# A change to a kernel

A Trainium2 kernel in raw Bass for eight cores. Each change is traced through the code before it is run; then its result is given, and at the end why.

## The inputs

From the reference program:

~~~python
kernel_name = 'mk_prb_d1_jaxref_1024_598236'
def setup_inputs(seed: int = 0):
    np.random.seed(seed)
    _w = jnp.asarray
    def _L0_attn_setup():
        import jax, jax.numpy as jnp
        import numpy as np
        D = 1024
        key = jax.random.key(seed)
        ks = jax.random.split(key, 7)
        s = D ** (-0.5)
        return {'x': jax.random.normal(ks[0], (8, 2048, D), dtype=jnp.float32), 'Wq': jax.random.normal(ks[1], (D, D), dtype=jnp.float32) * s, 'bq': jax.random.normal(ks[2], (D,), dtype=jnp.float32) * 0.01, 'Wk': jax.random.normal(ks[3], (D, D), dtype=jnp.float32) * s, 'bk': jax.random.normal(ks[4], (D,), dtype=jnp.float32) * 0.01, 'Wv': jax.random.normal(ks[5], (D, D), dtype=jnp.float32) * s, 'bv': jax.random.normal(ks[6], (D,), dtype=jnp.float32) * 0.01}
    _L0_attn_in = _L0_attn_setup()
    def _L0_ffn_setup():
        import jax, jax.numpy as jnp
        import numpy as np
        B, S, H, E = (2, 8192, 1024, 8)
        SCALE = 0.5
        key = jax.random.key(seed)
        k1, k2 = jax.random.split(key)
        x = jax.random.normal(k1, (B, S, H), dtype=jnp.float32)
        gate_w = jax.random.normal(k2, (E, H), dtype=jnp.float32) * 0.02
        coeff = SCALE * (1.0 + 0.05 * jnp.arange(E, dtype=jnp.float32))
        expert_w = coeff[:, None, None] * jnp.eye(H, dtype=jnp.float32)
        return {'x': x, 'gate_w': gate_w, 'expert_w': expert_w}
    _L0_ffn_in = _L0_ffn_setup()
    _d = {
        "L0_attn_x": _L0_attn_in["x"],
        "L0_attn_Wq": _L0_attn_in["Wq"],
        "L0_attn_bq": _L0_attn_in["bq"],
        "L0_attn_Wk": _L0_attn_in["Wk"],
        "L0_attn_bk": _L0_attn_in["bk"],
        "L0_attn_Wv": _L0_attn_in["Wv"],
        "L0_attn_bv": _L0_attn_in["bv"],
        "L0_ffn_gate_w": _L0_ffn_in["gate_w"],
        "L0_ffn_expert_w": _L0_ffn_in["expert_w"],
    }
    _x0 = _d["L0_attn_x"]
    _d["L0_attn_x"] = jax.random.normal(jax.random.fold_in(jax.random.key(seed), 1), (8, 4096, 1024), dtype=_x0.dtype)
    del _x0
    return _d
~~~

## The kernel

This version passes the check below. Parts that the changes do not touch are left out, as marked.

~~~python
import contextlib
import numpy as np
import ml_dtypes
import concourse.bass as bass
import concourse.mybir as mybir
from concourse.bass_utils import run_bass_kernel_spmd
F32 = mybir.dt.float32
BF16 = mybir.dt.bfloat16
U32 = mybir.dt.uint32
U8 = mybir.dt.uint8
Act = mybir.ActivationFunctionType
Alu = mybir.AluOpType
AX = mybir.AxisListType.X
S = 4096
D = 1024
E = 8
NT = S // 128
NB = S // 256
NP = 16 * NB
LEAD = 20
NX = 39
C0 = 104
R0 = 90
ROUTE_AT = {R0 + s: k for k, s in enumerate((0, 2, 3, 4, 5, 6, 7, 9))}
PRE = 8
G0 = -LEAD
def half(n):
    return 2 * C0 + 1 + 29 * n // 4
def units_before(c):
    if c <= 0:
        return PRE + max(0, c - G0) * 5 // 8
    return min(4 * NT, units_before(0) + c * 5 // 4)
def early(i):
    return i % 2 == 0 and 12 <= i
T_AT = {half(n): n for n in range(NX)}
H0_AT = {half(n) + 2: n for n in range(NX)}
H1_AT = {half(n) + 4: n for n in range(NX)}
BASE_AT = {c + 1: u // 4 for c in range(G0, NP)
           for u in range(units_before(c), units_before(c + 1)) if u % 4 == 3}
BASE_AT[-LEAD] = 1
LAST = max(NP, half(NX - 1) // 2 + 6)
GROUPS = [(i,) for i in range(4)] + [(i, i + 1) for i in range(4, NT, 2)]
STAT_AFTER = {2: 5, 3: 6, 4: 7}
STAT_AFTER.update({i: i // 2 + 5 for i in range(6, NT - 6, 2)})
def sub_step(b, k):
    return 16 * b + (-3, -2, -1)[k] if k < 3 else 16 * b + 2 * k - 5
SUB_AT = {sub_step(b, k): 8 * b + k for b in range(NB) for k in range(8)}
def build_nc():
    nc = bass.Bass("TRN2", target_bir_lowering=False, dynamic_dma_scratch_size=4096)
    def ext(name, shape, dt=F32):
        return nc.dram_tensor(name, shape, dt, kind="ExternalInput").ap()
    x_h = ext("x", [S, D])
    wq_h = ext("wq", [D, D])
    wk_h = ext("wk", [D, D])
    wv_h = ext("wvT", [D, D])
    ew_h = ext("ewp", [E * 256, 4096])
    gw_h = ext("gwb", [128, E * D])
    bqc_h = ext("bqc", [128, 8])
    bkc_h = ext("bkc", [128, 8])
    bvb_h = ext("bvb", [128, D])
    idm_h = ext("idm", [128, 128])
    idmb_h = ext("idmb", [128, 128], BF16)
    rc_h = ext("rc", [128, 288])
    tri_h = ext("tri", [128, 256], BF16)
    zb_h = ext("zb", [128, D], BF16)
    zf_h = ext("zf", [128, D])
    out_h = nc.dram_tensor("out", [S + 128, D], F32, kind="ExternalOutput").ap()
    s_Q = nc.dram_tensor("s_Q", [NB, 128, 2048], BF16, kind="Internal").ap()
    s_xnb = nc.dram_tensor("s_xnb", [S + 128, D], BF16, kind="Internal").ap()
    s_W = nc.dram_tensor("s_W", [E * 256, 4096], BF16, kind="Internal").ap()
    base = 4224
    RB = base + 131072
    def at(name, shape, dt, off):
        return nc.alloc_sbuf_tensor_at(name, shape, dt, offset=off)
    V = at("V", [128, NT * D], BF16, base)
    xnT = at("xnT", [128, NT * D], BF16, base + 65536)
    ring = at("ring", [128, LEAD * 512], F32, RB)
    Qb = at("Qb", [128, 2 * 2048], BF16, RB + 40960)
    run = at("run", [128, 512], F32, RB + 49152)
    acc = at("acc", [128, 512], F32, RB + 51200)
    stag = at("stag", [128, 2 * D], F32, RB + 53248)
    ZB = RB + 61440
    Wv = at("Wv", [128, 8 * D], BF16, RB)
    Wq = at("Wq", [128, 8 * D], BF16, RB + 16384)
    Wk = at("Wk", [128, 8 * D], BF16, RB + 32768)
    Mt = at("Mt", [128, 8 * D], BF16, RB)
    Qst = at("Qst", [128, 2 * 4096], BF16, RB + 16384)
    xin = at("xin", [128, 6 * D], F32, RB + 49152)
    xnb = at("xnb", [128, 4 * D], BF16, RB + 73728)
    bvb = at("bvb_s", [128, D], F32, ZB + 20480)
    gx = at("gx", [128, D], F32, ZB + 24576)
    g0x = at("g0x", [128, D], F32, RB + 43008)
    px1 = at("px1", [128, 3 * D], F32, RB + 49152)
    G1 = at("G1", [128, 3 * D], F32, ZB)
    G2 = at("G2", [128, 4 * D], F32, ZB + 12288)
    px = at("px", [128, 3 * D], F32, ZB)
    rc = at("rc_s", [128, 288], F32, ZB)
    tri = at("tri_s", [128, 256], BF16, ZB + 1152)
    mxr = at("mxr", [128, 32], F32, ZB + 1664)
    keyr = at("keyr", [128, 256], F32, ZB + 1792)
    kmr = at("kmr", [128, 32], F32, ZB + 2816)
# ... lines 102 to 120 left out
    SB = ZB + 28672
# ... lines 122 to 143 left out
    dump = at("dump", [128, D], U8, SB + 2912)
    V3 = V[:].rearrange("p (t f) -> p t f", t=NT)
    xnT4 = xnT[:].rearrange("p (t c s) -> p t c s", t=NT, c=8)
    Qb4 = Qb[:].rearrange("p (a c q) -> p a c q", a=2, c=8)
    ringP = ring[:].bitcast(BF16)
    EPS, ZERO, ONE = cst[:, 0:1], cst[:, 1:2], cst[:, 2:3]
# ... lines 150 to 152 left out
    def slot(j):
        o = 512 * (j % LEAD)
        return ring[:, o:o + 512]
    def ptile(c, t, q):
        o = 1024 * (c % LEAD) + 256 * t + 128 * q
        return ringP[:, o:o + 128]
    with contextlib.ExitStack() as es:
        def sem(name):
            return es.enter_context(nc.semaphore(name))
        pO = [es.enter_context(nc.psum_tensor(f"pO{q}", [128, D], F32)) for q in range(2)]
        pS = es.enter_context(nc.psum_tensor("pS", [128, D], F32))
        pM = es.enter_context(nc.psum_tensor("pM", [128, 512], F32))
        pE = es.enter_context(nc.psum_tensor("pE", [128, 512], F32))
# ... lines 166 to 179 left out
        a_xnb = sem("a_xnb")
        st_xnb = [sem(f"st_xnb{p}") for p in range(4)]
        t_tp = sem("t_tp")
        v_xnT = sem("v_xnT")
        a_xnT = sem("a_xnT")
        t_V = sem("t_V")
        v_V = sem("v_V")
        t_u = sem("t_u")
        a_u = sem("a_u")
# ... lines 189 to 197 left out
        a_Q = sem("a_Q")
        st_Q = [sem(f"st_Q{p}") for p in range(2)]
        ld_g1 = sem("ld_g1")
        ld_px = [sem(f"ld_px{p}") for p in range(3)]
        v_pd = sem("v_pd")
        ld_g2 = sem("ld_g2")
        ld_g7 = sem("ld_g7")
        v_g2 = sem("v_g2")
# ... lines 206 to 248 left out
        def _(sy):
            def load_x(i):
                p = i % 6
                sy.dma_start(xin[:, p * D:(p + 1) * D],
                             x_h[i * 128:(i + 1) * 128, :]).then_inc(ld_x[p], 16)
            def g_row(e):
                return gw_h[:, e * D:(e + 1) * D]
            load_x(0)
            sy.dma_start(identb[:], idmb_h).then_inc(ld_id, 16)
# ... lines 258 to 267 left out
            def x_used(i):
                sy.wait_ge(a_xnb, i + 1)
                if early(i):
                    sy.wait_ge(v_x, (i - 12) // 2 + 1)
            def store_xn(i):
                p = i % 4
                sy.dma_start(s_xnb[i * 128:(i + 1) * 128, :],
                             xnb[:, p * D:(p + 1) * D]).then_inc(st_xnb[p], 16)
            for i in range(NT - 6):
                x_used(i)
                load_x(i + 6)
# ... lines 279 to 282 left out
            def load_px(i):
                p = (i + 2) % 3
                if i >= 3:
                    sy.wait_ge(v_pd, i - 2)
                sy.dma_start(px1[:, p * D:(p + 1) * D],
                             x_h[i * 128:(i + 1) * 128, :]).then_inc(ld_px[p], 16)
# ... lines 289 to 292 left out
            for k, e in ((2, 0), (0, 2), (1, 3)):
                sy.dma_start(G1[:, k * D:(k + 1) * D], g_row(e)).then_inc(ld_g1, 16)
            x_used(30)
            load_px(1)
            store_xn(30)
            x_used(31)
            store_xn(31)
            for i in range(2, NT):
                load_px(i)
            sy.dma_start(s_xnb[S:S + 128, :], zb_h).then_inc(ld_z, 16)
            sy.dma_start(out_h[S:S + 128, :], zf_h).then_inc(ld_z, 16)
            def load_rx(i):
                p = i % 3
                if i >= 3:
                    sy.wait_ge(st_base[p], 16 * (i // 3))
                sy.dma_start(px[:, p * D:(p + 1) * D],
                             x_h[i * 128:(i + 1) * 128, :]).then_inc(ld_rx[p], 16)
            sy.wait_ge(v_pd, NT)
            sy.dma_start(G2[:, 3 * D:4 * D], g_row(7)).then_inc(ld_g7, 16)
            load_rx(0)
            load_rx(1)
            sy.wait_ge(v_g2, 1)
            load_rx(2)
            for i in range(NT):
                p = i % 3
                sy.wait_ge(a_base, i + 1)
                sy.dma_start(out_h[i * 128:(i + 1) * 128, :],
                             px[:, p * D:(p + 1) * D]).then_inc(st_base[p], 16)
                if i + 3 < NT:
                    load_rx(i + 3)
            for p in range(3):
                sy.wait_ge(st_base[p], 16 * ((NT + 2 - p) // 3))
            sy.dma_start(rc[:], rc_h).then_inc(ld_rc, 16)
            sy.dma_start(tri[:], tri_h).then_inc(ld_rc, 16)
# ... lines 327 to 339 left out
        def _(g):
            def load_wqk(n):
                wt, wh = (Wq, wq_h) if n < 8 else (Wk, wk_h)
                k = n % 8
                g.dma_start(wt[:, k * D:(k + 1) * D],
                            wh[k * 128:(k + 1) * 128, :]).then_inc(ld_wqk, 16)
            g.wait_ge(ld_x[0], 16)
            for k in range(8):
                g.dma_start(Wv[:, k * D:(k + 1) * D],
                            wv_h[k * 128:(k + 1) * 128, :]).then_inc(ld_wv[k], 16)
            for k, ts in enumerate(GROUPS):
                if k < 4:
                    continue
# ... lines 353 to 364 left out
            def cast_w(n):
                r = slice(64 * n, 64 * n + 64)
                g.dma_start(s_W[r, :].rearrange("r (k f) -> (r k) f", f=D),
                            ew_h[r, :].rearrange("r (k f) -> (r k) f", f=D)
                            ).then_inc(cw, 16)
# ... lines 370 to 377 left out
                        g.wait_ge(t_l, G // 8)
                    g.tensor_tensor(acc[:], P0, P1, op=Alu.add).then_inc(p_sum, 1)
                else:
                    g.wait_ge(p_sum, G)
                    g.tensor_tensor(acc[:], acc[:], P0, op=Alu.add).then_inc(p_add, 1)
                    adds += 1
                    g.wait_ge(p_add, adds)
                    g.tensor_tensor(acc[:], acc[:], P1, op=Alu.add).then_inc(p_sum, 1)
                if G % 8 == 7:
                    g.wait_ge(p_sum, G + 1)
                    g.tensor_tensor(acc[:, 0:256], acc[:, 0:256], acc[:, 256:512],
                                    op=Alu.add).then_inc(p_fold, 1)
            added = 0
            scattered = 0
            def all_scattered():
                if scattered >= 1:
                    g.wait_ge(st_y[0], 16 * ((scattered + 1) // 2))
                if scattered >= 2:
                    g.wait_ge(st_y[1], 16 * (scattered // 2))
            def add_out(b, q):
                i = 2 * b + q
                g.wait_ge(a_O, i + 1)
                g.wait_ge(st_base[i % 3], 16 * (i // 3 + 1))
                g.dma_start(out_h[i * 128:(i + 1) * 128, :], stag[:, q * D:(q + 1) * D],
                            accum_op=Alu.add).then_inc(st_out, 16)
            def gather_w(n, h):
                if n >= 1:
                    g.wait_ge(t_H, 2 * (n - 1) + h + 1)
                g.indirect_dma_start(
                    We[:, h * 4096:(h + 1) * 4096], None,
                    s_W, bass.IndirectOffsetOnAxis(widx[:, 2 * n + h:2 * n + h + 1], 0)
                ).then_inc(ld_w[h], 16)
            def gather_x(n):
                if n >= 1:
                    g.wait_ge(t_xT, n)
                g.indirect_dma_start(
                    xg[:], None, s_xnb, bass.IndirectOffsetOnAxis(perm[:, n:n + 1], 0)
                ).then_inc(ld_xg, 16)
            def scatter_y(n):
                g.wait_ge(a_y, 2 * n + 2)
                g.wait_ge(st_out, 16 * added)
                all_scattered()
                g.indirect_dma_start(
                    out_h, bass.IndirectOffsetOnAxis(perm[:, n:n + 1], 0),
                    ye[:, (n % 2) * D:(n % 2 + 1) * D], None,
                    compute_op=Alu.add).then_inc(st_y[n % 2], 16)
            pending = []
            for c in range(-LEAD, LAST + 1):
                G = (c + 3) // 2
                if c % 2 == 1 and 0 <= G < 8 * NB and G % 8 > 1:
                    psum(G)
                if c % 16 == 15 and 0 <= (c + 1) // 2 < 8 * NB:
                    psum((c + 1) // 2)
                if c % 16 == 0 and 0 <= c < NP:
                    psum(c // 2 + 1)
                n = (c + 18) // 3
                if c % 3 == 0 and 0 <= n < 32:
                    cast_w(n)
                if c == R0 + 10:
                    g.wait_ge(v_perm, 1)
                    for p in range(4):
                        g.wait_ge(st_xnb[p], 16 * 8)
                    g.wait_ge(ld_z, 32)
                    gather_x(0)
                    g.wait_ge(v_perm, 2)
                    g.wait_ge(cw, 16 * 32)
                    gather_w(0, 0)
                    gather_w(0, 1)
                    for p in range(3):
                        g.wait_ge(st_base[p], 16 * ((NT + 2 - p) // 3))
                if c % 16 == 0 and 16 <= c < NP:
                    pending.append(c // 16 - 1)
                due = pending and not C0 <= c <= half(NX - 1) // 2
                for h in (2 * c - 1, 2 * c):
                    if h in T_AT and T_AT[h] + 1 < NX:
                        gather_x(T_AT[h] + 1)
                    if h in H0_AT and H0_AT[h] + 1 < NX:
                        gather_w(H0_AT[h] + 1, 0)
                        due = pending
                    if h in H1_AT and H1_AT[h] + 1 < NX:
                        gather_w(H1_AT[h] + 1, 1)
                if due:
                    b = pending.pop()
                    all_scattered()
                    add_out(b, 0)
                    add_out(b, 1)
                    added += 2
                for h in (2 * c - 2, 2 * c - 1):
                    if h in H1_AT:
                        scatter_y(H1_AT[h])
                        scattered += 1
            g.wait_ge(st_out, 32 * (NB - 1))
            g.wait_ge(st_y[0], 16 * 20)
            g.wait_ge(st_y[1], 16 * 19)
        @blk.vector
        def _(v):
            v.memset(cst[:, 0:1], 1e-5)
            v.memset(cst[:, 1:2], 0.0).then_inc(v_cst, 1)
            v.memset(ONE, 1.0)
            v.memset(logit[:], 0.0)
            def stat(k):
                ts = GROUPS[k]
                for i in ts:
                    p = i % 6
                    v.wait_ge(ld_x[p], 16 * (i // 6 + 1))
                    if i >= 4:
                        v.drain()
                    for h in range(2):
                        o = (i % 4) * 12 + 6 * h
                        v.bn_stats(st6[:, o:o + 6],
                                   xin[:, p * D + h * 512:p * D + (h + 1) * 512])
                v.drain()
                for i in ts:
                    o = (i % 4) * 12
                    v.bn_aggr(mv[:, 2 * i:2 * i + 2], st6[:, o:o + 12])
                v.drain()
                a, b = ts[0], ts[-1] + 1
                mvk = mv[:, 2 * a:2 * b].rearrange("p (i m) -> p i m", m=2)
                v.tensor_scalar(nmean[:, a:b], mvk[:, :, 0], -1.0, None,
                                op0=Alu.mult).then_inc(v_stat, 1)
            def unit(xt, row, i, out):
                v.drain()
                v.scalar_tensor_tensor(dump[:], xt, nmean[:, i:i + 1], row,
                                       op0=Alu.add, op1=Alu.mult, accum_out=out)
            def pass1(i):
                p = (i + 2) % 3
                v.wait_ge(ld_px[p], 16 * (i // 3 + 1))
                xt = px1[:, p * D:(p + 1) * D]
                if not early(i):
                    unit(xt, gx[:], i, logit[:, 8 * i + 1:8 * i + 2])
                unit(xt, G1[:, 0:D], i, logit[:, 8 * i + 2:8 * i + 3])
                unit(xt, G1[:, D:2 * D], i, logit[:, 8 * i + 3:8 * i + 4])
                v.drain()
                v.sem_inc(v_pd, 1)
            for k in range(4):
                stat(k)
            for i in range(4):
                v.wait_ge(t_tp, i + 1)
                v.tensor_copy(xnT[:, i * D:(i + 1) * D], (pMb, pEb)[i % 2][:]
                              ).then_inc(v_xnT, 1)
            stat(4)
            v.wait_ge(ld_bv, 16)
            pV = [pO[0], pO[1], pS]
            for i in range(NT):
                v.wait_ge(t_V, i + 1)
                v.tensor_tensor(V[:, i * D:(i + 1) * D], pV[i % 3][:], bvb[:],
                                op=Alu.add).then_inc(v_V, 1)
                if i in STAT_AFTER:
                    stat(STAT_AFTER[i])
                if i == 7:
                    v.wait_ge(ld_gx, 32)
                    v.tensor_tensor(gx[:], gx[:], g0x[:], op=Alu.subtract).then_inc(v_gx, 1)
                if i == 8:
                    v.wait_ge(ld_c, 48)
                    v.tensor_copy(bqb, bqc[:])
                    v.tensor_copy(bkb, bkc[:]).then_inc(v_pre, 1)
                if i % 2 == 1 and i + 5 < NT and early(i + 5):
                    p = (i + 5) % 6
                    unit(xin[:, p * D:(p + 1) * D], gx[:], i + 5,
                         logit[:, 8 * i + 41:8 * i + 42])
                    v.drain()
                    v.sem_inc(v_x, 1)
                if i == 29:
                    v.wait_ge(ld_g1, 48)
                    for k in range(2):
                        v.tensor_tensor(G1[:, k * D:(k + 1) * D], G1[:, k * D:(k + 1) * D],
                                        G1[:, 2 * D:3 * D], op=Alu.subtract)
                if i == 30:
                    pass1(0)
            for i in range(1, NT):
                pass1(i)
            v.wait_ge(a_cq, 1)
            v.wait_ge(ld_g2, 48)
            for k in range(4):
                if k == 3:
                    v.wait_ge(ld_g7, 16)
                op = v.tensor_tensor(G2[:, k * D:(k + 1) * D], G2[:, k * D:(k + 1) * D],
                                     G1[:, 2 * D:3 * D], op=Alu.subtract)
            op.then_inc(v_g2, 1)
            def unit2(u):
                i, r = divmod(u, 4)
                p = i % 3
                if r == 0:
                    v.wait_ge(ld_rx[p], 16 * (i // 3 + 1))
                unit(px[:, p * D:(p + 1) * D], G2[:, r * D:(r + 1) * D], i,
                     logit[:, 8 * i + 4 + r:8 * i + 5 + r])
                if r == 3:
                    v.drain()
                    v.sem_inc(v_rd, 1)
            for u in range(PRE):
                unit2(u)
            def runmax(j):
                k = j % 16
                b = j // 16
                v.wait_ge(a_S, j + 1)
                ps = pS[:, (j % 2) * 512:(j % 2 + 1) * 512]
                if k == 0:
                    if b >= 1:
                        v.wait_ge(t_mT, b)
                    v.tensor_copy(run[:], ps).then_inc(v_max, 1)
                else:
                    v.drain()
                    v.tensor_tensor(run[:], run[:], ps, op=Alu.max).then_inc(v_max, 1)
                if k == 15:
                    v.drain()
                    v.tensor_tensor(run[:, 0:256], run[:, 0:256], run[:, 256:512],
                                    op=Alu.max).then_inc(v_fold, 1)
            def rowmax(b):
                v.wait_ge(t_mT, b + 1)
                v.tensor_reduce(mx[:], pM[:, 0:256].rearrange("p (q k) -> p q k", q=2),
                                axis=AX, op=Alu.max)
                v.drain()
                v.tensor_tensor(mx[:], mx[:], cq[:, 2 * b:2 * b + 2], op=Alu.add)
                v.drain()
                v.tensor_tensor(mx[:], mx[:], cq[:, 2 * b:2 * b + 2],
                                op=Alu.subtract).then_inc(v_mx, 1)
            def sub(G):
                if G % 8 == 0:
                    v.wait_ge(t_mB, G // 8 + 1)
                o = 512 * ((2 * G) % LEAD)
                s4 = ring[:, o:o + 1024].rearrange("p (t q) -> p t q", t=4)
                v.tensor_tensor(s4, s4, pM[:, 256:512].unsqueeze(1).to_broadcast([128, 4, 256]),
                                op=Alu.subtract).then_inc(v_sub, 1)
            L3 = logit[:].rearrange("p (i e) -> p i e", e=8)
            key3 = keyr[:].rearrange("p (i e) -> p i e", e=8)
            oh_ie = ohr[:].rearrange("p (e i) -> p i e", e=8)
            oh_ei = ohr[:].rearrange("p (e i) -> p e i", e=8)
            cnt3 = cpr[:, 0:256].rearrange("p (e i) -> p e i", e=8)
# ... lines 606 to 615 left out
            def mid(ap, n):
                return ap.unsqueeze(1).to_broadcast([128, n, ap.shape[1]])
            def last(ap, n):
                return ap.unsqueeze(2).to_broadcast([128, ap.shape[1], n])
            def route(k):
                v.drain()
# ... lines 622 to 633 left out
                if k == 1:
# ... lines 635 to 640 left out
                    v.drain()
                    v.tensor_tensor(exr[:], Fr[:], cpr[:, 0:256], op=Alu.subtract)
                    v.tensor_tensor(cm3, last(N8, 32), mid(J128, 8), op=Alu.is_gt)
                    v.drain()
# ... lines 645 to 647 left out
                    v.drain()
                    v.tensor_tensor(B8, BI8, TT8, op=Alu.subtract)
                if k == 2:
                    v.scalar_tensor_tensor(
                        B8, B8, 128.0, exr[:].rearrange("p (e i) -> p e i", e=8)[:, :, 0],
                        op0=Alu.mult, op1=Alu.subtract)
                    v.tensor_tensor(ofr[:], exr[:], cpr[:, 256:512], op=Alu.add)
                    v.drain()
# ... lines 656 to 704 left out
            for c in range(-LEAD, LAST + 1):
# ... lines 706 to 717 left out
                for u in range(units_before(c), units_before(c + 1)):
                    unit2(u)
                if c in ROUTE_AT:
                    route(ROUTE_AT[c])
            v.drain()
            v.wait_ge(ld_fin, 32)
            for q in range(2):
                v.wait_ge(t_last, q + 1)
                v.scalar_tensor_tensor(fin[:, q * D:(q + 1) * D], pO[q][:], linv[:, q:q + 1],
                                       fin[:, q * D:(q + 1) * D], op0=Alu.mult,
                                       op1=Alu.add).then_inc(v_fin, 1)
        @blk.scalar
        def _(a):
            a.wait_ge(v_cst, 1)
            a.activation(lnv[:, 0:1], EPS, Act.Ln, bias=EPS, scale=1.0)
            def small(k):
                b, e = GROUPS[k][0], GROUPS[k][-1] + 1
                a.wait_ge(v_stat, k + 1)
                mvk = mv[:, 2 * b:2 * e].rearrange("p (i m) -> p i m", m=2)
                a.drain()
                a.activation(lnv[:, 0:e - b], mvk[:, :, 1], Act.Ln, bias=EPS, scale=1.0)
                a.drain()
                a.activation(rstd[:, b:e], lnv[:, 0:e - b], Act.Exp, bias=ZERO,
                             scale=-0.5).then_inc(a_rstd, 1)
            def norm(i):
                if i < 4:
                    a.drain()
                    a.activation(nmr[:, i:i + 1], nmean[:, i:i + 1], Act.Copy, bias=0.0,
                                 scale=rstd[:, i:i + 1])
                    a.drain()
                elif i % 2 == 0:
                    a.wait_ge(p_nmr, i // 2 - 1)
                if i >= 4:
                    a.wait_ge(t_tp, i - 3)
                    a.wait_ge(st_xnb[i % 4], 16 * (i // 4))
                a.activation(xnb[:, (i % 4) * D:(i % 4 + 1) * D],
                             xin[:, (i % 6) * D:(i % 6 + 1) * D], Act.Identity,
                             bias=nmr[:, i:i + 1], scale=rstd[:, i:i + 1]
                             ).then_inc(a_xnb, 1)
            tpb = [pMb, pEb]
            def keep(i):
                a.wait_ge(t_tp, i + 1)
                a.copy(xnT[:, i * D:(i + 1) * D], tpb[i % 2][:]).then_inc(a_xnT, 1)
            for i in range(4):
                small(i)
                norm(i)
            small(4)
            norm(4)
            norm(5)
            keep(4)
            keep(5)
            small(5)
            norm(6)
            norm(7)
            for i in range(6, NT):
                keep(i)
                if i % 2 == 0 and i + 2 < NT:
                    small(i // 2 + 3)
                if i + 2 < NT:
                    norm(i + 2)
            a.wait_ge(t_u, 1)
            a.copy(ub[:], pM[:, 48:56]).then_inc(a_u, 1)
            pX = [pO[0], pO[1], pS]
            a.wait_ge(v_V, NT)
            for p in range(4):
                a.wait_ge(st_xnb[p], 16 * 8)
            for k in range(3):
                a.dma_start(G2[:, k * D:(k + 1) * D],
                            gw_h[:, (4 + k) * D:(5 + k) * D]).then_inc(ld_g2, 16)
            for c in range(8):
                a.wait_ge(t_M, c + 1)
                a.copy(Mt[:, c * D:(c + 1) * D], pX[c % 3][:]).then_inc(a_M, 1)
            bank = [pO[0][:, 0:512], pO[0][:, 512:D], pO[1][:, 0:512], pO[1][:, 512:D],
                    pS[:, 0:512], pS[:, 512:D]]
            a.wait_ge(p_rs1, 1)
            def base(i):
                a.wait_ge(v_rd, i + 1)
                xp = px[:, (i % 3) * D:(i % 3 + 1) * D]
                a.activation(xp, xp, Act.Identity, bias=nmr[:, i:i + 1],
                             scale=rs1[:, i:i + 1]).then_inc(a_base, 1)
            a.wait_ge(t_vb, 1)
            a.copy(vb[:], pM[:, 0:9]).then_inc(a_vb, 1)
            a.wait_ge(a_vb, 1)
            a.activation(cq[:], pM[:, 16:48], Act.Identity, bias=vb[:, 8:9],
                         scale=1.0).then_inc(a_cq, 1)
            for k in range(64):
                gq, j = divmod(k, 8)
                a.wait_ge(t_Q, k + 1)
                if gq == 0:
                    dst = Qb4[:, :, j, :]
                else:
                    if gq >= 3 and j == 0:
                        a.wait_ge(st_Q[gq % 2], 32 * ((gq - 1) // 2))
                    dst = Qst[:].rearrange("p (g a c q) -> p g a c q", g=2, a=2, c=8)[
                        :, gq % 2, :, j, :]
                a.activation(dst, bank[k % 6].rearrange("p (a q) -> p a q", a=2),
                             Act.Identity, bias=vb[:, j:j + 1], scale=1.0).then_inc(a_Q, 1)
                if j == 7 and gq >= 1:
                    a.wait_ge(a_Q, k + 1)
                    for h in range(2):
                        a.dma_start(s_Q[2 * gq + h],
                                    Qst[:, (gq % 2) * 4096 + h * 2048:
                                        (gq % 2) * 4096 + (h + 1) * 2048]
                                    ).then_inc(st_Q[gq % 2], 16)
            base(0)
            def evict_x(n):
                a.wait_ge(t_xT, n + 1)
                if n >= 1:
                    a.wait_ge(t_H, 2 * n)
                a.copy(xgT[:], pEb[:]).then_inc(a_xT, 1)
            def evict_y(n, h):
                a.wait_ge(t_H, 2 * n + h + 1)
                if n >= 2 and h == 0:
                    a.wait_ge(st_y[n % 2], 16 * (n // 2))
                o = (n % 2) * D + h * 512
                a.copy(ye[:, o:o + 512], pE[:]).then_inc(a_y, 1)
            def evict_job(h):
                if h in T_AT:
                    evict_x(T_AT[h])
                if h in H0_AT:
                    evict_y(H0_AT[h], 0)
                if h in H1_AT:
                    evict_y(H1_AT[h], 1)
            for c in range(-LEAD, LAST + 1):
                if c % 16 == 15 and 0 <= c < NP - 1:
                    b = c // 16
                    a.wait_ge(v_l, b + 1)
                    a.wait_ge(t_PV, c + 1)
                    if b >= 1:
                        a.wait_ge(st_out, 32 * b)
                    for q in range(2):
                        a.activation(stag[:, q * D:(q + 1) * D], pO[q][:], Act.Copy,
                                     bias=0.0, scale=linv[:, q:q + 1]).then_inc(a_O, 1)
                evict_job(2 * c)
                j = c + LEAD
                if j < NP:
                    a.wait_ge(t_S, j + 1)
                    if c >= 0:
                        a.wait_ge(p_sum, c // 2 + 1)
                    if j == 8:
                        a.wait_ge(st_Q[1], 32 * 4)
                        a.wait_ge(st_Q[0], 32 * 3)
                    a.copy(slot(j), pS[:, (j % 2) * 512:(j % 2 + 1) * 512]).then_inc(a_S, 1)
                    if j % 16 == 15 and j // 16 + 2 < NB:
                        b = j // 16 + 2
                        a.dma_start(Qb[:, (b % 2) * 2048:(b % 2 + 1) * 2048],
                                    s_Q[b]).then_inc(ld_Qb[b % 2], 16)
                if c - 1 in SUB_AT:
                    G = SUB_AT[c - 1]
                    a.wait_ge(v_sub, G + 1)
                    o = 512 * ((2 * G) % LEAD)
                    src = ring[:, o:o + 1024].rearrange("p (a s) -> p a s", a=2)
                    dst = ringP[:, 2 * o:2 * o + 2048].rearrange(
                        "p (a s) -> p a s", a=2)[:, :, 0:512]
                    a.activation(dst, src, Act.Exp, bias=ZERO,
                                 scale=1.0 / 32.0).then_inc(a_P, 1)
# ... lines 874 to 877 left out
        def _(t):
            t.wait_ge(ld_id, 16)
            tpb = [pMb, pEb]
            def turn(i):
                t.wait_ge(a_xnb, i + 1)
                if i >= 6:
                    t.wait_ge(a_xnT, i - 5)
                elif i >= 2:
                    t.wait_ge(v_xnT, i - 1)
                for dc in range(8):
                    tr = t.transpose(tpb[i % 2][:, dc * 128:(dc + 1) * 128],
                                     xnb[:, (i % 4) * D + dc * 128:
                                         (i % 4) * D + (dc + 1) * 128], identb[:])
                tr.then_inc(t_tp, 1)
            pX = [pO[0], pO[1], pS]
            def vmm(i, dc):
                for h in range(2):
                    mm = t.matmul(pX[i % 3][:, h * 512:(h + 1) * 512], xnT4[:, i, dc, :],
                                  Wv[:, dc * D + h * 512:dc * D + (h + 1) * 512],
                                  start=(dc == 0), stop=(dc == 7))
                return mm
            for i in range(3):
                turn(i)
            t.wait_ge(v_xnT, 3)
            for dc in range(8):
# ... lines 903 to 905 left out
                for i in range(3):
                    mm = vmm(i, dc)
                    if dc == 7:
                        mm.then_inc(t_V, 1)
            for i in range(3, NT):
                if 3 < i < NT - 1:
                    turn(i + 1)
                t.wait_ge(v_xnT, 4) if i == 3 else t.wait_ge(a_xnT, i - 3)
                t.wait_ge(v_V, i - 2)
                for dc in range(8):
                    mm = vmm(i, dc)
# ... lines 917 to 927 left out
            for c in range(8):
                if c < 3:
                    t.wait_ge(v_V, (NT - 1, NT, NT - 2)[c])
                else:
                    t.wait_ge(a_M, c - 2)
# ... lines 933 to 944 left out
            for ec in range(8):
                t.matmul(pM[:, 8:9], bkb[:, ec:ec + 1].to_broadcast([128, 128]),
                         bqb[:, ec:ec + 1], start=(ec == 0), stop=(ec == 7))
            for i in range(NT):
                for dc in range(8):
                    mm = t.matmul(pM[:, 16 + i:17 + i], xnT4[:, i, dc, :], ub[:, dc:dc + 1],
# ... lines 951 to 978 left out
            def pv(c):
# ... lines 980 to 984 left out
                if c == NP - 1:
                    for q in range(2):
# ... lines 987 to 992 left out
                        mm.then_inc(t_last, 1)
                    return
                for kt in range(2):
                    for q in range(2):
# ... lines 997 to 1000 left out
                                          V3[:, 2 * k + kt, h * 512:(h + 1) * 512],
                                          start=(k + kt == 0), stop=(k == 15 and kt == 1))
                mm.then_inc(t_PV, 1)
            def turn_xg(n):
                t.wait_ge(ld_xg, 16 * (n + 1))
                t.wait_ge(a_y, 2 * n) if n else t.wait_ge(v_perm, 1)
                for dc in range(8):
                    tr = t.transpose(pEb[:, dc * 128:(dc + 1) * 128],
                                     xg[:, dc * 128:(dc + 1) * 128], identb[:])
                tr.then_inc(t_xT, 1)
            def expert(n, h):
                t.wait_ge(ld_w[h], 16 * (n + 1))
                t.wait_ge(a_xT, n + 1) if h == 0 else t.wait_ge(a_y, 2 * n + 1)
                for dc in range(8):
                    mm = t.matmul(pE[:], xgT[:, dc * 128:(dc + 1) * 128],
                                  We[:, h * 4096 + dc * 512:h * 4096 + (dc + 1) * 512],
                                  start=(dc == 0), stop=(dc == 7))
                mm.then_inc(t_H, 1)
            def job(h):
                if h in T_AT:
                    turn_xg(T_AT[h])
                if h in H0_AT:
                    expert(H0_AT[h], 0)
                if h in H1_AT:
                    expert(H1_AT[h], 1)
            for c in range(-LEAD, LAST + 1):
                if 0 <= c < NP:
                    pv(c)
                job(2 * c)
                if c + LEAD < NP:
                    scores(c + LEAD)
                b = (c + 4) // 16
                if (c + 4) % 16 == 0 and 0 <= b < NB:
                    t.wait_ge(v_fold, b + 1)
                    if b == 0:
                        t.wait_ge(a_cq, 1)
                    else:
                        t.wait_ge(v_sub, 8 * b)
                    if b >= 2:
                        t.wait_ge(v_l, b - 1)
                    for q in range(2):
                        tr = t.transpose(pM[:, q * 128:(q + 1) * 128],
                                         run[:, q * 128:(q + 1) * 128], ident[:])
                    tr.then_inc(t_mT, 1)
                b = (c + 3) // 16
                if (c + 3) % 16 == 0 and 0 <= b < NB:
                    t.wait_ge(v_mx, b + 1)
                if (c + 3) % 16 == 0 and b >= 1:
                    t.wait_ge(p_fold, b)
                    for q in range(2):
                        lm = t.matmul(pM[:, q:q + 1], acc[:, q * 128:(q + 1) * 128],
                                      ONE, start=True, stop=True)
                    lm.then_inc(t_l, 1)
                if (c + 3) % 16 == 0 and 0 <= b < NB:
                    for q in range(2):
                        tr = t.transpose(pM[:, 256 + q * 128:256 + (q + 1) * 128],
                                         mx[:, q:q + 1].to_broadcast([128, 128]), ident[:])
                    tr.then_inc(t_mB, 1)
                if c == R0 + 1:
                    t.wait_ge(v_oh, 1)
                    t.matmul(pE[:, 0:256], tri[:, 128:256], ohr[:], start=True, stop=True)
                    t.matmul(pE[:, 256:512], tri[:, 0:128], ohr[:],
                             start=True, stop=True).then_inc(t_cnt, 1)
                if c == R0 + 8:
                    t.wait_ge(v_inv, 2)
                    for i in range(NT):
                        mm = t.matmul(pE[:, 0:78], Ar[:, i * 128:(i + 1) * 128],
                                      Bvr[:, i * 78:(i + 1) * 78],
                                      start=(i == 0), stop=(i == NT - 1))
                    mm.then_inc(t_inv, 1)
                job(2 * c + 1)
    return nc
def _host_inputs(inputs):
    f32 = np.float32
    bf = ml_dtypes.bfloat16
    def arr(n):
        return np.asarray(inputs[n], f32)
    ew = arr("L0_ffn_expert_w")
    p = np.arange(128, dtype=f32)
    rc = np.zeros((128, 288), f32)
    rc[:, 0:8] = 8 - np.arange(8)
    rc[:, 8:40] = 128 * np.arange(32)
    rc[:, 40:79] = 128 * np.arange(1, 40)
    rc[:, 79:118] = np.arange(39)
    rc[:, 118:150] = np.arange(1, 33)
    rc[:, 150:278] = np.arange(128)
    rc[:, 278] = p
    rc[:, 279] = S + 128 + p
    rc[:, 280] = 2 * p
    tri = np.zeros((128, 256), f32)
    tri[:, 0:128] = p[:, None] < p[None, :]
    tri[:, 128:256] = 1.0
    ewp = ew.reshape(E, 2, 512, 8, 128).transpose(0, 4, 1, 3, 2).reshape(E * 256, 4096)
    return {
        "wq": np.ascontiguousarray(arr("L0_attn_Wq")),
        "wk": np.ascontiguousarray(arr("L0_attn_Wk")),
        "wvT": np.ascontiguousarray(arr("L0_attn_Wv").T),
        "ewp": np.ascontiguousarray(ewp),
        "gwb": np.ascontiguousarray(np.broadcast_to(
            arr("L0_ffn_gate_w").reshape(1, E * D), (128, E * D))),
        "bqc": np.ascontiguousarray(arr("L0_attn_bq").reshape(8, 128).T),
        "bkc": np.ascontiguousarray(arr("L0_attn_bk").reshape(8, 128).T),
        "bvb": np.ascontiguousarray(np.broadcast_to(arr("L0_attn_bv"), (128, D))),
        "idm": np.eye(128, dtype=f32),
        "idmb": np.eye(128, dtype=bf),
        "rc": rc,
        "tri": tri.astype(bf),
        "zb": np.zeros((128, D), bf),
        "zf": np.zeros((128, D), f32),
    }
_NC_CACHE = {}
def kernel(L0_attn_x, L0_attn_Wq, L0_attn_bq, L0_attn_Wk, L0_attn_bk,
           L0_attn_Wv, L0_attn_bv, L0_ffn_gate_w, L0_ffn_expert_w):
    inputs = dict(L0_attn_Wq=L0_attn_Wq, L0_attn_bq=L0_attn_bq,
                  L0_attn_Wk=L0_attn_Wk, L0_attn_bk=L0_attn_bk, L0_attn_Wv=L0_attn_Wv,
                  L0_attn_bv=L0_attn_bv, L0_ffn_gate_w=L0_ffn_gate_w,
                  L0_ffn_expert_w=L0_ffn_expert_w)
    shared = _host_inputs(inputs)
    x = np.asarray(L0_attn_x, np.float32)
    in_maps = []
    for b in range(8):
        m = dict(shared)
        m["x"] = np.ascontiguousarray(x[b])
        in_maps.append(m)
    if S not in _NC_CACHE:
        _NC_CACHE[S] = build_nc()
    nc = _NC_CACHE[S]
    res = run_bass_kernel_spmd(nc, in_maps, core_ids=list(range(8)))
    return np.stack([np.asarray(r["out"], np.float32)[:S] for r in res.results])
~~~

## The check

Each version is built for the chip and then run in the instruction-level simulator with its race detector on. The run must end, and the outputs must be finite and agree with the reference within bounds. A version can fail by a data race, a semaphore race, a deadlock, NaN or inf, wrong values, a read of memory that it has not written, or a refusal by the build. The simulator fills memory that was never written with NaN and refuses most reads of bytes that still belong to an earlier tile.

## Change 1, to the kernel above

~~~diff
--- before.py
+++ after.py
@@ -19,13 +19,13 @@
 NP = 16 * NB
 LEAD = 20
 NX = 39
-C0 = 104
+C0 = 106
 R0 = 90
-ROUTE_AT = {R0 + s: k for k, s in enumerate((0, 2, 3, 4, 5, 6, 7, 9))}
+ROUTE_AT = {R0 + s: k for k, s in enumerate((0, 3, 4, 5, 6, 7, 8, 11))}
 PRE = 8
 G0 = -LEAD
 def half(n):
-    return 2 * C0 + 1 + 29 * n // 4
+    return 2 * C0 + 1 + 27 * n // 4
 def units_before(c):
     if c <= 0:
         return PRE + max(0, c - G0) * 5 // 8
@@ -40,7 +40,7 @@
 BASE_AT[-LEAD] = 1
 LAST = max(NP, half(NX - 1) // 2 + 6)
 GROUPS = [(i,) for i in range(4)] + [(i, i + 1) for i in range(4, NT, 2)]
-STAT_AFTER = {2: 5, 3: 6, 4: 7}
+STAT_AFTER = {0: 4, 2: 5, 3: 6, 4: 7}
 STAT_AFTER.update({i: i // 2 + 5 for i in range(6, NT - 6, 2)})
 def sub_step(b, k):
     return 16 * b + (-3, -2, -1)[k] if k < 3 else 16 * b + 2 * k - 5
@@ -433,7 +433,7 @@
                 n = (c + 18) // 3
                 if c % 3 == 0 and 0 <= n < 32:
                     cast_w(n)
-                if c == R0 + 10:
+                if c == R0 + 12:
                     g.wait_ge(v_perm, 1)
                     for p in range(4):
                         g.wait_ge(st_xnb[p], 16 * 8)
@@ -515,7 +515,6 @@
                 v.wait_ge(t_tp, i + 1)
                 v.tensor_copy(xnT[:, i * D:(i + 1) * D], (pMb, pEb)[i % 2][:]
                               ).then_inc(v_xnT, 1)
-            stat(4)
             v.wait_ge(ld_bv, 16)
             pV = [pO[0], pO[1], pS]
             for i in range(NT):
@@ -537,14 +536,11 @@
                          logit[:, 8 * i + 41:8 * i + 42])
                     v.drain()
                     v.sem_inc(v_x, 1)
-                if i == 29:
-                    v.wait_ge(ld_g1, 48)
-                    for k in range(2):
-                        v.tensor_tensor(G1[:, k * D:(k + 1) * D], G1[:, k * D:(k + 1) * D],
-                                        G1[:, 2 * D:3 * D], op=Alu.subtract)
-                if i == 30:
-                    pass1(0)
-            for i in range(1, NT):
+            v.wait_ge(ld_g1, 48)
+            for k in range(2):
+                v.tensor_tensor(G1[:, k * D:(k + 1) * D], G1[:, k * D:(k + 1) * D],
+                                G1[:, 2 * D:3 * D], op=Alu.subtract)
+            for i in range(NT):
                 pass1(i)
             v.wait_ge(a_cq, 1)
             v.wait_ge(ld_g2, 48)
@@ -778,12 +774,6 @@
             a.wait_ge(t_u, 1)
             a.copy(ub[:], pM[:, 48:56]).then_inc(a_u, 1)
             pX = [pO[0], pO[1], pS]
-            a.wait_ge(v_V, NT)
-            for p in range(4):
-                a.wait_ge(st_xnb[p], 16 * 8)
-            for k in range(3):
-                a.dma_start(G2[:, k * D:(k + 1) * D],
-                            gw_h[:, (4 + k) * D:(5 + k) * D]).then_inc(ld_g2, 16)
             for c in range(8):
                 a.wait_ge(t_M, c + 1)
                 a.copy(Mt[:, c * D:(c + 1) * D], pX[c % 3][:]).then_inc(a_M, 1)
@@ -812,6 +802,13 @@
                         :, gq % 2, :, j, :]
                 a.activation(dst, bank[k % 6].rearrange("p (a q) -> p a q", a=2),
                              Act.Identity, bias=vb[:, j:j + 1], scale=1.0).then_inc(a_Q, 1)
+                if k == 15:
+                    a.wait_ge(v_V, NT)
+                    for p in range(4):
+                        a.wait_ge(st_xnb[p], 16 * 8)
+                    for r in range(3):
+                        a.dma_start(G2[:, r * D:(r + 1) * D],
+                                    gw_h[:, (4 + r) * D:(5 + r) * D]).then_inc(ld_g2, 16)
                 if j == 7 and gq >= 1:
                     a.wait_ge(a_Q, k + 1)
                     for h in range(2):
@@ -1056,12 +1053,12 @@
                         tr = t.transpose(pM[:, 256 + q * 128:256 + (q + 1) * 128],
                                          mx[:, q:q + 1].to_broadcast([128, 128]), ident[:])
                     tr.then_inc(t_mB, 1)
-                if c == R0 + 1:
+                if c == R0 + 2:
                     t.wait_ge(v_oh, 1)
                     t.matmul(pE[:, 0:256], tri[:, 128:256], ohr[:], start=True, stop=True)
                     t.matmul(pE[:, 256:512], tri[:, 0:128], ohr[:],
                              start=True, stop=True).then_inc(t_cnt, 1)
-                if c == R0 + 8:
+                if c == R0 + 10:
                     t.wait_ge(v_inv, 2)
                     for i in range(NT):
                         mm = t.matmul(pE[:, 0:78], Ar[:, i * 128:(i + 1) * 128],
~~~

### Trace

1. The hunks in order.
 - Constants: `C0` 104→106, `half` slope 29/4→27/4, and `ROUTE_AT` offsets 0,3,4,5,6,7,8,11. These move the jobs on pE/pEb, `xg`, `We`, `ye`.
 - `STAT_AFTER` gains `0: 4`; this touches `st6`, `mv`, `nmean`, `v_stat`.
 - GpSimd's first gathers move from `R0 + 10` to `R0 + 12`.
 - Vector: `stat(4)` leaves the place before the V loop.
 - Vector: the G1 subtraction and `pass1(0)` move behind the V loop (`ld_g1`, `ld_px`, `v_pd`).
 - Scalar: the three G2 loads and their waits on `v_V` and `st_xnb` move to k = 15 of the Q evictions (`ld_g2`).
 - Tensor: count matmuls go to `R0 + 2`, inversion matmuls to `R0 + 10` (pE).

2. Job spacing. half(0)=213, half(1)=219, half(2)=226, half(38)=213+256=469. Gaps are 6 or 7, and each job occupies offsets 0, 2, 4, so no two dictionaries share a half step. The last H1 is 473; its scatter condition `(2 * c - 2, 2 * c - 1)` meets it at c=237. LAST=max(256, 234+6)=256, so all 39 jobs are issued. The final waits of 20 and 19 increments match the 20 even and 19 odd n.

3. Can the smaller gap overwrite a buffer? At n=0→1, H1 is 217 and T is 219. `turn_xg(1)` has `t.wait_ge(a_y, 2 * n)`, value 2, so pE is evicted first. `gather_x(1)` waits `t_xT` 1 before it overwrites `xg`. `gather_w(n, h)` waits `t_H` 2(n-1)+h+1, and `evict_x(1)` waits `t_H` 2 before `xgT` is rewritten. `evict_y(2, 0)` waits `st_y[0]` 16. Each reuse carries a count, so spacing is only timing.

4. Can GpSimd hold up the attention loop? At a middle trip, c=109, `h` = 217 or 218; T(1)=219 is met at c=110 through 2c-1. GpSimd waits there for tensor work of the same c. Scalar at c=110 needs `p_sum` 56, supplied by psum(55). That is the odd-step psum of c=107 by G=(c+3)//2, unless replaced at a block boundary: G%8=7, so it is issued at c=107. It precedes the wait, so no circle.

5. Output adds. A block is pushed at c=16(b+1) and scalar needs `st_out` at 16(b+1)+15. H0 jobs recur every 3 or 4 steps, so the add falls inside that window. Late: H0 of n=37 is 464, c=232, after the push at 224; the push at 240 lies beyond 234 and is taken at once. This closes.

6. Routing. Vector route(0) is at 90, count matmuls at tensor c=92 under `t.wait_ge(v_oh, 1)`, route(1) at 93. Route(6) is at 98, inversion matmuls at 100 under `v_inv` 2, route(7) at 101. GpSimd gathers at 102 under `v_perm` 1 and 2; first T is at c=106. Each stage stays after its printed producer. Base work ends when 20+c*5/4 reaches 128, c=87, before routing at 90. The route bodies are partly left out, but their indices keep their order.

7. G1 and `pass1(0)`. Does a later read find px1 overwritten? pass1(0) reads slot 2; load_px(1) and load_px(2) fill slots 0 and 1; load_px(3) refills slot 2 only after `v_pd` 1. G1 is loaded once and overwritten through px only after `v_pd` 32, with its third part held until `v_g2`. `unit` begins with `v.drain()`, so the subtraction is visible to the first unit. V tile 31 precedes them and waits only on `t_V`, so no new circle arises.

8. G2 loads. G2[0:3D] is ZB+12288 to ZB+24576, over `xnb` and `bvb`. The moved block keeps `a.wait_ge(v_V, NT)` and all four `st_xnb` waits at 128, so the add of bvb, the transposes (through the V matmuls that follow them) and the stores are finished. TensorE matmuls complete in program order, as the Trainium skill's TensorE page states. Loop variable r does not disturb k. Vector waits `ld_g2` 48 after `a_cq`; the Q loop through k=15 has no printed wait on vector's G2 work. At k=15 the DMA precedes the Qst stores and touches other bytes. The old wait also stood before the Mt copies: those wait `t_M`, whose matmuls wait `v_V` for banks, and Wv's reads come earlier on TensorE. This closes.

9. `stat(4)`. Could tensor need tile 4 before V tile 0 is produced? Now vector waits `t_V` 1, adds tile 0, then does `stat(4)` as the fifth `v_stat`; scalar `small(4)`, `norm(4)` give `a_xnb` 5, which `turn(4)` awaits. The first three `t_V` increments come at dc=7 of the opening loop. `turn(3)` must sit in that loop, in lines 903–905, because vector waits `t_tp` 4 before its V loop. `turn(3)` needs `a_xnb` 4, from `small(3)` and `norm(3)`, and `v_xnT` 2, both free of `stat(4)`.

10. `turn(4)` itself: the printed loop issues turn(5) onward, because `3 < i` excludes i=3. It lies either in 903–905 or in 917–927, both left out. In the first place the circle would be closed: turn(4) → a_xnb 5 → v_stat 5 → t_V 1 → turn(4). In the second, at i=3, `t.wait_ge(v_V, 1)` has been met and `stat(4)` follows that add, so it runs. The printed lines do not decide between them.

11. The rest of `stat(4)`: `st6` columns for tiles 4 and 5 reuse those of 0 and 1 after `v.drain()`. The V add of tile 0 touches none of these. Order stays 4, 5, 6, 7, so the `v_stat` counts still match `small(k)`. stat(5) at i=2 still precedes turn(6), issued at i=5. x loads 4 and 5 have no dependence on V.

12. Weighing. No printed line yields a race, a wrong count or an illegal operand. The riskiest new access is the G2 load over `xnb` and `bvb`, closed by the kept `v_V` and `st_xnb` waits. The one open danger is the deadlock of step 10, which depends on an unseen placement of `turn(4)`. The forecast is a pass, with a deadlock as the clear alternative.

Verdict before the run: it passes the check (chance of passing: 62 in 100).

### Result

The version passed the check. It also gave the right result on a Trainium2 chip.

## Why change 1 passed

A near version failed with a data race:

~~~text
RaceCondition: Single-core race (core 0)
READ(Qst_54) without proper synchronization with prior op WRITE(Qst_54) which is Activation instruction #123, but this READ is only synchronized with Activation instructions through #122. The current op is SDMA packets on HWDGE queue of Activation (qActDynamicHW) engines 0,1,2,3,4,5,6,7,8,9,10,11,12,13,14,15 (#3 on engine 0).
Prior Instruction I-4288 : ACT Activation out=[dt.bfloat16@Qst_54_set+4608:[[8192, 128], [2048, 2], [1, 256]]] in=[dt.float32@pS_set:[[1024, 128], [1, 512]], dt.float32@vb_100_set+2:[[9, 128], [1, 1]], 1, 0] func=ActivationFunctionType.Identity  update:S[a_Q]++1
[cut]
~~~

From that version to this one:

~~~diff
--- before.py
+++ after.py
@@ -807,7 +807,7 @@
                     for p in range(4):
                         a.wait_ge(st_xnb[p], 16 * 8)
-                    for k in range(3):
-                        a.dma_start(G2[:, k * D:(k + 1) * D],
-                                    gw_h[:, (4 + k) * D:(5 + k) * D]).then_inc(ld_g2, 16)
+                    for r in range(3):
+                        a.dma_start(G2[:, r * D:(r + 1) * D],
+                                    gw_h[:, (4 + r) * D:(5 + r) * D]).then_inc(ld_g2, 16)
                 if j == 7 and gq >= 1:
                     a.wait_ge(a_Q, k + 1)
~~~

The easiest place to break was scalar's Q loop. The moved G2 block stands between `gq, j = divmod(k, 8)` and `a.wait_ge(a_Q, k + 1)`. That wait alone, among the printed lines, holds the Qst stores until the evictions have finished. The block's loop uses `r`, so at k=15 the wait is still for 16 and covers k=8 to 15, the writers of group 1.

In the near version the inner loop reuses `k` and leaves it at 2, while `gq` and `j` stay 1 and 7. The stores to `s_Q` still run, but behind a wait for 3.

The message fits. Its write starts at 4608 = 4096 + 2·256, so gq=1, j=2, which is k=10 and bank 10 % 6 = 4, the first half of `pS`. The read being ordered only through the preceding Activation, k=9, is likely due to reuse of bank 3 by k=9 and k=15; those tensor lines are left out.

The rule comes from the code and the message: issuing a DMA on scalar's queue does not order it after the activations issued before it, so a DMA that reads what they wrote needs a wait that covers them or an explicit drain first. The kernel before the change had no inner loop ahead of that wait in the Q loop.

The trace in hindsight. Step 8 decided it: "Loop variable r does not disturb k" is the point on which the two versions differ, and the kept `v_V` and `st_xnb` waits guard G2.

Step 4 has one false claim: "GpSimd waits there for tensor work of the same c". At c=110 `gather_x(2)` waits for `t_xT` 2, from job 219 = 2·109 + 1, so tensor's step is 109. Its finding that no circle arises stands.

Steps 6, 9, 10 and 11 rest partly on left-out lines. The pass settles the doubt of step 10: `turn(4)` cannot precede the first `t_V` increment, or the run would not have ended.

To carry over. When a block is moved into a loop, check that its own loop variable does not rebind a name that a later wait in the same trip computes its count from.
